# A change to a kernel

A Trainium2 kernel in raw Bass. Each change is traced through the code before it is run; then its result is given, and at the end why.

## The inputs

From the reference program:

~~~python
kernel_name = 'mk_xattn_ffn_d2_seqx_r8_412e62'
~~~

The reference program's inputs, by name, type and shape:

~~~text
x: float32 [8, 128, 256]
ctx_2048: float32 [8, 128, 256]
L0_xattn_encoding: float32 [2, 1, 1, 256, 8]
L0_xattn_Wq: float32 [128, 128]
L0_xattn_bq: float32 [128]
L0_xattn_Wk: float32 [128, 128]
L0_xattn_bk: float32 [128]
L0_xattn_Wv: float32 [128, 128]
L0_xattn_bv: float32 [128]
L0_xattn_Wm: float32 [128, 128]
L0_xattn_bm: float32 [128]
L0_ffn_router_weight: float32 [16, 256]
L0_ffn_e_bias: float32 [16]
L0_ffn_w_up: float32 [16, 256, 128]
L0_ffn_w_down: float32 [16, 128, 256]
L0_ffn_shared_up: float32 [256, 512]
L0_ffn_shared_down: float32 [512, 256]
L1_xattn_Wq: float32 [256, 256]
L1_xattn_Wk: float32 [256, 256]
L1_xattn_Wv: float32 [256, 256]
L1_ffn_W: float32 [256, 256]
L1_ffn_bias: float32 [256]
L1_ffn_rw1: float32 [64, 256]
L1_ffn_rb1: float32 [64]
L1_ffn_rw2: float32 [32, 64]
L1_ffn_rb2: float32 [32]
L1_ffn_A: float32 [16, 16, 256]
L1_ffn_B: float32 [16, 256, 16]
L1_ffn_gates: float32 [16]
~~~

## The kernel

This version passes the check below. Parts that the changes do not touch are left out, as marked.

~~~python
import itertools
import math
from contextlib import ExitStack
import numpy as np
import concourse.bass as bass
from concourse import mybir
F32 = mybir.dt.float32
BF16 = mybir.dt.bfloat16
I32 = mybir.dt.int32
ALU = mybir.AluOpType
ACT = mybir.ActivationFunctionType
AX_X = mybir.AxisListType.X
P = 128
NB = 8
D = 256
HD = 8
LN_EPS = 1e-5
RMS_EPS = 1e-6
SCALE = HD ** -0.5
TERMS = 6
ROWS = 64
MAX_ROW = 46
VROW = 40
QUADS = 4
SETS = 3
PAIRS = 8
NE = 16
INTER = 128
SHARED = 512
NCH = NE + SHARED // INTER
TOK = NB * P
HALF = TOK // 2
RH = 64
# ... lines 34 to 56 left out
def build(nc, t, out):
    with ExitStack() as ctx:
        def sb(name, shape, dt=F32):
            return ctx.enter_context(nc.sbuf_tensor(name, shape, dt))
        def sem(name):
            return ctx.enter_context(nc.semaphore(name))
        psum = ctx.enter_context(nc.psum_tensor("psum", [P, 8, 512], F32))
# ... lines 64 to 70 left out
        xn = [sb(f"xn{i}", [P, D]) for i in range(2)]
# ... lines 72 to 90 left out
        vt = [sb(f"vt{i}", [P, 2, 16, VROW]) for i in range(2)]
# ... lines 92 to 102 left out
        xnT = low_flat[:, 0:2 * TOK].rearrange("p (f n) -> p f n", f=2)
# ... lines 104 to 111 left out
        before = sb("before", [P, P], BF16)
# ... lines 113 to 137 left out
        xT1 = sb("xT1", [P, 2, P])
        sq = sb("sq", [P, 2 * D])
# ... lines 140 to 152 left out
        nrb1 = sb("nrb1", [2 * RH, 2])
        eh = sb("eh", [2 * RH, HALF // 2])
        zh = sb("zh", [2 * RH, HALF // 2])
# ... lines 156 to 168 left out
        misc_full = sem("misc_full")
        misc_free = sem("misc_free")
        st_full = sem("st_full")
        exp_done = sem("exp_done")
        pv_done = sem("pv_done")
# ... lines 174 to 208 left out
        wide_done = sem("wide_done")
# ... lines 210 to 213 left out
        x_copied = sem("x_copied")
# ... lines 215 to 245 left out
        stacked_v = sem("stacked_v")
# ... lines 247 to 262 left out
        def misc(u):
            return psum[:, 4 + (u % 3 if u < A_END else u % 2), :]
# ... lines 265 to 281 left out
        def tile_w(n, t_):
            at = 2 * (n % 2) + t_
# ... lines 284 to 293 left out
        def gather_buf(b, k):
            at = (2 * b + k) * D + (2 * b + k >= NB) * (NCH - NE) * INTER
# ... lines 296 to 331 left out
        for use_ in PROLOGUE:
            PRO_AT[use_] = N_PRO
            N_PRO += banks_of(use_)
        A_AT, A_END = {}, N_PRO
        for b_ in range(NB):
# ... lines 337 to 340 left out
        def first_use(start, uses, steps, flags, b):
            if isinstance(b, int):
                return start + sum(count(uses, steps, flags, x) for x in range(b))
            per = count(uses, steps, flags, 1)
            return start + count(uses, steps, flags, 0) - per + per * b
        CHUNK = NCH // 4
        FFN_IN = 16 * (2 * 4 + 2)
        B_EARLY = 6
# ... lines 349 to 358 stand in the diff
            return B_END + C_PRO.index((kind, b)) + 1
# ... lines 360 to 408 stand in the diff
            return ((0, 1, 2, 3), (4, 5), (6, 7))[n]
        def dh_cols(n):
            return (slice(0, 2 * P), slice(0, P), slice(P, 2 * P))[n]
        def xt_bank(b):
            return psum[:, 4 + b % 2, :]
        wm_bank, lg_bank, rank_bank = psum[:, 6, 0:D], psum[:, 7, 0:NB * NE], psum[:, 6, 0:P + NE]
# ... lines 415 to 433 left out
        def take_third(eng, par, tens=slice(0, 2)):
# ... lines 435 to 588 left out
        def _(pe):
# ... lines 590 to 676 left out
            def a_use(use, bank, u):
                kind, b = use[0:2]
                late = any(u == A_AT["v+wm", x] + 3 for x in range(NB - 1))
# ... lines 680 to 700 left out
            for b in range(NB):
                for spot in range(2 * PAIRS):
                    step = spot // 2
# ... lines 704 to 715 left out
            def transposes(blocks, bank):
                for n, blk in enumerate(blocks):
                    last = nc.tensor.transpose(bank[:, n * P:(n + 1) * P], blk, eye[:])
                last.then_inc(misc_full, 1)
# ... lines 720 to 815 left out
            for n in range(2 * N_SHARED):
# ... lines 817 to 819 left out
                if n in (3, 4):
# ... lines 821 to 827 stand in the diff
            def d_use(kind, n, bank):
                if kind == "dxT":
                    pe.wait_ge(xn_ready, 3 * NB + n + 1)
                    transposes([d_xn(n)[:, f * P:(f + 1) * P] for f in range(2)], bank)
# ... lines 832 to 838 stand in the diff
                            last = nc.tensor.matmul(bank[RH * (i % 2):RH * (i % 2) + RH, at:at + P], w1[:, f, :],
                                                    xnT[:, f, b * P:(b + 1) * P], start=(f == 0), stop=(f == 1))
                    last.then_inc(misc_full, 1)
                else:
                    pe.wait_ge(silu_done, 1 + 2 * n)
                    for j in range(4):
# ... lines 845 to 864 stand in the diff
                elif kind == "qT":
                    transposes([qkn[:, 0, f * P:(f + 1) * P] for f in range(2)], bank)
                elif kind == "v":
# ... lines 868 to 870 left out
                    last.then_inc(misc_full, 1)
# ... lines 872 to 874 left out
            def scores_c(b, k):
                par = b % SETS
                pe.wait_ge(exp_done, NB * PAIRS + b * C_STEPS + k)
                if k == 0:
                    for half in range(2):
                        pe.wait_ge(keys_c[par][half], 16 * (b // SETS + 1))
                        if b:
# ... lines 882 to 889 stand in the diff
                            at, rows = 2 * pp + ch, slice(ROWS * s, ROWS * s + ROWS)
                            last = nc.tensor.matmul(exp_buf(k)[:, s, at * P:(at + 1) * P],
# ... lines 892 to 895 left out
            def pv_c(b, par, k):
                pe.wait_ge(exp_done, NB * PAIRS + b * C_STEPS + k + 2)
                if k % 2 == 0:
                    pe.wait_ge(pv_free, NB + 2 * b + k // 2 + 1)
                v = vt[par][:].rearrange("m a h r -> m (a h) r")
                for pp in range(2):
                    for j in range(4):
                        h = 4 * pp + j
                        at = 4 * (j % 2) + 2 * pp + j // 2
                        g = 2 * (k % 2) + pp
                        last = nc.tensor.matmul(pv_bank(k // 2)[32 * j:32 * j + 32, g * P:(g + 1) * P],
                                                v[:, 8 * k + h, 8:40], prob[k % 2][:, at * P:(at + 1) * P],
                                                start=True, stop=True)
                last.then_inc(pv_done, 1)
# ... lines 910 to 959 left out
            def place_queries(part, made):
                pe.wait_ge(made, NB + 1)
                for g, kp in itertools.product(range(4), range(2)):
                    rows = slice(32 * g, 32 * g + 32)
                    last = nc.tensor.matmul(psum[:, 4 + g, kp * D:(kp + 1) * D],
                                            place[rows, part, 16 * kp:16 * kp + 16, :].rearrange("c l t -> c (l t)"),
                                            parts[0][rows, 0, part, :], start=(part == 0 and kp == 0), stop=(part == 2),
                                            skip_group_check=True)
# ... lines 968 to 974 stand in the diff
            pe.wait_ge(relu_done, 3 * N_SHARED)
            pro_use("xT", 1)
            pro_use("q", 1)
            pe.wait_ge(misc_free, pro_gone("q", 0))
            pe.wait_ge(y_out, TILE_PAIRS)
            pro_use("qT", 0)
# ... lines 981 to 983 left out
            place_queries(1, mid_done)
# ... lines 985 to 1031 stand in the diff
                if b >= 2:
                    pe.wait_ge(wt_done, b - 1)
                    pe.wait_ge(result, min(b - 1, N_RAW))
# ... lines 1035 to 1039 left out
            def delta(b):
                pe.wait_ge(wt_done, b + 1)
                for f in range(2):
# ... lines 1043 to 1071 stand in the diff
                    flip_wxa(b + 1)
                delta(b)
        @block.scalar
        def _(act):
            def exps(b, k):
                act.wait_ge(st_full, b * PAIRS + k + 1)
                nc.scalar.activation(prob[(b * PAIRS + k) % 3][:], exp_buf(k).rearrange("p a n -> p (a n)"), ACT.Exp,
                                     scale=SCALE).then_inc(exp_done, 1)
            def first_parts(b):
# ... lines 1081 to 1083 left out
                nc.scalar.copy(parts[b % 2][:, :, 0, :], qk[:]).then_inc(hi_done, 1)
            def second_parts(b):
                act.wait_ge(rest_done, b + 1)
                nc.scalar.copy(parts[b % 2][:, :, 1, :], qk_rest[:]).then_inc(mid_done, 1)
            def take_values(b):
                u = A_AT["v+wm", b - 1]
                act.wait_ge(misc_full, u + 1)
                if b >= 2:
                    act.wait_ge(pv_done, QUADS * (b - 1))
# ... lines 1093 to 1126 left out
            def activate(c, g):
# ... lines 1128 to 1130 left out
                nc.scalar.activation(rel[n % 2][:, 0:width], psum[:, n % 2, 0:width], ACT.Relu).then_inc(relu_done, 1)
# ... lines 1132 to 1140 left out
            nc.scalar.activation(sc[:], sc[:], ACT.Exp, scale=-1.0).then_inc(sig_ready, 1)
            def square_keys(p):
                act.wait_ge(k_full, p + 1)
                nc.scalar.activation(k_squares(p), psum[:, p, :], ACT.Square).then_inc(k_squared, 1)
                nc.scalar.copy(k_flat(p), psum[:, p, :]).then_inc(k_raw, 1)
# ... lines 1146 to 1151 left out
            def keys_mid(p):
                act.wait_ge(k_rest, p + 1)
                nc.scalar.copy(k_parts(p)[:, :, 1, :], qk_rest[:]).then_inc(k_mid, 1)
# ... lines 1155 to 1174 left out
            for n in range(TILE_PAIRS):
                if n + 1 < TILE_PAIRS:
                    take_weights(n + 1)
                wide = len(tiles_of(n)) * P
                act.wait_ge(u_full, n + 1)
                nc.scalar.activation(rel[n % 2][:, 0:wide], psum[:, n % 2, 0:wide], ACT.Relu).then_inc(r_done, 1)
                act.wait_ge(r_done, n + 1)
                nc.scalar.activation(act2[n % 2][:, 0:wide], rel[n % 2][:, 0:wide], ACT.Square).then_inc(s_done, 1)
# ... lines 1183 to 1191 left out
            def squares(b, full, bank):
                act.wait_ge(misc_full, full)
                nc.scalar.activation(sq[:, 0:D], bank[:, 0:D], ACT.Square).then_inc(sq_done, 1)
            def guess_roots(b):
                act.wait_ge(ss_ready, b + 1)
                nc.scalar.activation(log_s[:], ss[b % 2][:], ACT.Ln, bias=eps_v[:, b:b + 1], scale=1.0
                                     ).then_inc(log_done, 1)
                act.wait_ge(log_done, 2 * b + 1)
                nc.scalar.activation(guess[b % 2][:, 0, :], log_s[:], ACT.Exp, bias=lead[:], scale=-0.5
                                     ).then_inc(log_done, 1)
                act.wait_ge(log_done, 2 * b + 2)
                nc.scalar.activation(guess[b % 2][:, 1, :], guess[b % 2][:, 0, :], ACT.Square).then_inc(guessed, 1)
            def first_parts_c(full, bank, par, gone):
                act.wait_ge(misc_full, full)
                if gone == 0:
                    act.wait_ge(placed, 4)
                elif gone is not None:
                    act.wait_ge(parts_c[par], gone * 48)
                nc.scalar.copy(parts[par][:, 0, 0, :], bank[:, 0:D]).then_inc(hi_done, 1)
# ... lines 1211 to 1216 stand in the diff
                               ).then_inc(stacked_a, 1)
            def pro_split(b):
                act.wait_ge(parts_out[b], parts_count(NB - 2 + b))
                first_parts_c(pro_full("qT", b), pro_bank("qT", b), b, None)
                second_parts_c(pro_gone("qT", b), b)
            squares(0, pro_full("q", 0), pro_bank("q", 0))
            guess_roots(0)
            squares(1, pro_full("q", 1), pro_bank("q", 1))
            pro_split(0)
            guess_roots(1)
# ... lines 1227 to 1248 stand in the diff
                nc.scalar.activation(ln_log[:, blocks], ln_v[:, blocks], ACT.Ln).then_inc(ln_step, 1)
                act.wait_ge(ln_step, 3 * j + 1)
                nc.scalar.activation(ln_g[:, 0, blocks], ln_log[:, blocks], ACT.Exp, bias=lead[:], scale=-0.5
                                     ).then_inc(ln_step, 1)
                act.wait_ge(ln_step, 3 * j + 2)
                nc.scalar.activation(ln_g[:, 1, blocks], ln_g[:, 0, blocks], ACT.Square).then_inc(ln_step, 1)
# ... lines 1255 to 1309 stand in the diff
            take_wxa(1)
            gap_exp(1)
# ... lines 1312 to 1314 left out
        def _(pool):
            steps = Steps(pool, pool_step)
            def rotate(ready):
                pool.wait_ge(misc_free, ready)
# ... lines 1319 to 1325 left out
            def negate(ready, half):
                pool.wait_ge(misc_free, ready)
# ... lines 1328 to 1335 left out
            nc.gpsimd.memset(vt[1][:], 0.0).then_inc(init, 1)
# ... lines 1337 to 1366 left out
            for b in range(NB):
# ... lines 1368 to 1371 left out
                if b + 3 < NB:
                    rotate(A_AT["k", b + 3] + 1)
                    rest(b + 3, (b + 3) % 2)
                    if b + 4 < NB:
                        pool.wait_ge(misc_free, PRO_AT["q", 2] + 1 if b == 0 else A_AT["q", b + 2] + 1)
# ... lines 1377 to 1426 left out
            for b in range(NB):
                pool.wait_ge(xn_ready, 3 * NB + b + 1)
# ... lines 1429 to 1435 stand in the diff
        def _(dve):
            steps = Steps(dve, dve_step)
            def rsqrt(o, var, scale, eps, n, work=None):
                v, a = work or (rs_v[:, 0:n], rs_a[:, 0:n])
                steps.then(nc.vector.tensor_scalar(v, var, scale * ROOT_GAIN ** 2,
# ... lines 1441 to 1474 left out
            def factors(ten, bank):
# ... lines 1476 to 1479 left out
                last.then_inc(misc_free, 1)
# ... lines 1481 to 1483 left out
            def row_max(pair, s, bank):
                half, p4 = pair // 4, pair % 4
                nc.vector.tensor_reduce(mx[:, half, :, 4 * s + p4:4 * s + p4 + 1],
                                        bank.rearrange("n (b m) -> n b m", b=2), AX_X, ALU.max).then_inc(misc_free, 1)
            def take_maxT(half, bank):
                nc.vector.tensor_copy(mT[:, half, :], bank.bitcast(BF16)[0:24, 0:D]).then_inc(misc_free, 1)
# ... lines 1490 to 1493 left out
            def flip(b):
                dve.wait_ge(pv_done, b * QUADS + QUADS)
# ... lines 1496 to 1713 left out
            def take_turned(n):
                dve.wait_ge(t_full, n + 1)
                nc.vector.tensor_copy(tile_xT(n), psum[:, 6 + n % 2, :]).then_inc(t_done, 1)
            def take_tile_y(n):
# ... lines 1718 to 1720 left out
                nc.vector.tensor_copy(used(tile_y(n), n), used(psum[:, 2 + n % 2, :], n)).then_inc(y_out, 1)
            def add_experts(first, n):
                for b in range(first, first + n):
                    dve.wait_ge(gathered[b], 32)
                for k in range(2):
                    for b in range(first, first + n):
                        last = nc.vector.scalar_tensor_tensor(
                            out=xall[:, b, :], in0=gather_buf(b, k), scalar=weight[:, k, b:b + 1], in1=xall[:, b, :],
                            op0=ALU.mult, op1=ALU.add)
                    steps.then(last)
            def attend_norm(first, n, added=False):
                if not added:
                    add_experts(first, n)
                steps.then(bn_stats_of(first, n))
                for b in range(first, first + n):
                    last = nc.vector.bn_aggr(mv[:, b, :], stats[:, b, :])
                steps.then(last)
                steps.then(nc.vector.tensor_scalar(eps_v[:, first:first + n], mv[:, first:first + n, 1],
                                                   HD * RMS_EPS, HD * RMS_EPS * LN_EPS, ALU.mult, ALU.add))
            def center(b, par):
                nc.vector.tensor_scalar(xn[par][:], xall[:, b, :], mv[:, b, 0:1], None, ALU.subtract
                                        ).then_inc(xn_ready, 1)
# ... lines 1743 to 1748 left out
            def scale_keys(p):
                dve.wait_ge(k_raw, p + 1)
                nc.vector.tensor_tensor(heads(k_flat(p)), heads(k_flat(p)), rope_ab[:, 0, 0, 64 * p:64 * p + 64
                                        ].unsqueeze(2).broadcast_to((P, 64, HD)), ALU.mult).then_inc(k_scaled, 1)
# ... lines 1753 to 1762 left out
            def scale_queries(b, bank):
# ... lines 1764 to 1769 left out
                nc.vector.tensor_tensor(heads(qkn[:, 0]), heads(bank[:, 0:D]),
                                        rs[:].unsqueeze(2).broadcast_to((P, 32, HD)), ALU.mult).then_inc(misc_free, 1)
            def c_use(kind, par, bank, b):
                if kind == "xT":
                    nc.vector.tensor_copy(xT1[:], bank[:, 0:D].rearrange("p (f n) -> p f n", f=2)
# ... lines 1775 to 1785 stand in the diff
                    dve.wait_ge(lo_done, NB + b)
                    if b == 0:
                        dve.wait_ge(k_lo, CTX_PAIRS)
                    nc.vector.tensor_tensor(qk_rest[:, 0, :], bank[:, 0:D], parts[par][:, 0, 0, :], ALU.subtract
                                            ).then_inc(misc_free, 1)
                elif kind == "v":
                    nc.vector.tensor_copy(vt[par][:].rearrange("m a h r -> m (a h) r")[:, :, 8:16],
                                          bank[:, 0:D].rearrange("m (h d) -> m h d", d=HD)).then_inc(misc_free, 1)
                else:
                    nc.vector.tensor_tensor(rows_of(b), bank[:, 0:D], rows_of(b), ALU.add).then_inc(misc_free, 1)
            def divide_c(b, i):
                dve.wait_ge(pv_done, NB * QUADS + b * C_STEPS + 2 * (i + 1))
# ... lines 1798 to 1807 left out
            def c_pro(use):
                dve.wait_ge(misc_full, pro_full(*use))
                c_use(use[0], use[1] % 2, pro_bank(*use), use[1])
            def stack_placed(g):
                dve.wait_ge(placed, g + 1)
                nc.vector.tensor_copy(qstk[0][:, 2 * g:2 * g + 2, :].rearrange("p k n -> p (k n)"), psum[:, 4 + g, :]
                                      ).then_inc(stacked_v, 1)
# ... lines 1815 to 1836 left out
            attend_norm(1, 1)
            center(1, 1)
            sum_squares(0)
            c_pro(("xT", 1))
            scale_queries(0, pro_bank("q", 0))
# ... lines 1842 to 1859 stand in the diff
                for b in range(first, first + n):
                    last = nc.vector.bn_aggr(mv[:, b, :], stats[:, b, :])
                steps.then(last)
                nc.vector.tensor_scalar(ln_v[:, blocks], mv[:, blocks, 1], float(HD), HD * LN_EPS, ALU.mult, ALU.add
                                        ).then_inc(ln_ready, 1)
            def ln_roots(j, first, n):
                blocks = slice(first, first + n)
                dve.wait_ge(ln_step, 3 * j + 3)
                steps.then(nc.vector.tensor_tensor(rs_a[:, blocks], ln_v[:, blocks], ln_g[:, 1, blocks], ALU.mult))
                steps.then(nc.vector.scalar_tensor_tensor(out=rstd[:, blocks], in0=rs_a[:, blocks], scalar=3 * HD / KAPPA,
# ... lines 1870 to 1896 stand in the diff
                nc.vector.tensor_tensor(top_i[:, 0:4], top[1][:, 0:4], top[0][:, 0:4], ALU.subtract
                                        ).then_inc(gap_done, 1)
            def weights_of(c):
                h0, h1 = hot[0][:, 0:4, :], hot[1][:, 0:4, :]
                dve.wait_ge(egap_done, c + 1)
                steps.then(nc.vector.tensor_scalar(top[0][:, 0:4], top_i[:, 0:4], 1.0, None, ALU.add))
                steps.then(nc.vector.reciprocal(top[0][:, 0:4], top[0][:, 0:4]))
                steps.then(nc.vector.tensor_tensor(top[1][:, 0:4], top_i[:, 0:4], top[0][:, 0:4], ALU.mult))
# ... lines 1905 to 1965 stand in the diff
                nc.vector.tensor_tensor(wxa[b % 4][:].rearrange("p (e r) -> p e r", e=NE),
                                        src[:, D:2 * D].rearrange("p (e r) -> p e r", e=NE),
                                        spread(comb[:, b, :], NE, D // NE), ALU.mult).then_inc(wxa_done, 1)
            def finish(b):
# ... lines 1970 to 1996 stand in the diff
    half, p4, s, d = np.meshgrid(np.arange(2), np.arange(4), np.arange(2), np.arange(HD), indexing="ij")
# ... lines 1998 to 2000 left out
    k_, s_, d_ = np.meshgrid(np.arange(PAIRS), np.arange(2), np.arange(HD), indexing="ij")
# ... lines 2002 to 2032 left out
    for s_ in range(2):
# ... lines 2034 to 2052 left out
~~~

## The check

Each version is built for the chip and then run in the instruction-level simulator with its race detector on. The run must end, and the outputs must be finite and agree with the reference within bounds. A version can fail by a data race, a semaphore race, a deadlock, NaN or inf, wrong values, a read of memory that it has not written, or a refusal by the build. The simulator fills memory that was never written with NaN and refuses most reads of bytes that still belong to an earlier tile.

## Change 1, to the kernel above

~~~diff
--- before.py
+++ after.py
@@ -349,10 +349,9 @@
         N_SHARED = NCH - NE
         SHARED_OF = ((0, 4), (4, 2), (6, 2))
         B_END = A_END
-        C_PRO = [("v", 0), ("xT", 0), ("q", 0), ("xT", 1), ("q", 1), ("qT", 0), ("qT", 1), ("xT", 2), ("q", 2)]
-        C_GONE = [("v", 0), ("xT", 0), ("xT", 1), ("q", 0), ("qT", 0), ("q", 1), ("qT", 1), ("xT", 2), ("q", 2)]
-        C_BANK = {("v", 0): 4, ("xT", 0): 5, ("q", 0): 6, ("xT", 1): 0, ("q", 1): 1, ("qT", 0): 2, ("xT", 2): 3,
-                  ("qT", 1): 2, ("q", 2): 4 + (B_END + 8) % 2}
+        C_PRO = [("v", 0), ("xT", 0), ("q", 0), ("xT", 1), ("q", 1), ("qT", 0), ("qT", 1)]
+        C_GONE = [("v", 0), ("xT", 0), ("xT", 1), ("q", 0), ("qT", 0), ("q", 1), ("qT", 1)]
+        C_BANK = {("v", 0): 4, ("xT", 0): 5, ("q", 0): 6, ("xT", 1): 0, ("q", 1): 1, ("qT", 0): 2, ("qT", 1): 2}
         def pro_bank(kind, b):
             return psum[:, C_BANK[kind, b], :]
         def pro_full(kind, b):
@@ -360,49 +359,45 @@
         def pro_gone(kind, b):
             return B_END + C_GONE.index((kind, b)) + 1
         C_STEPS = 4
-        AHEAD = {"v": 1, "o": -1, "xT": 3, "q": 3, "qT": 2}
-        D_EARLY = {(5, 5): ("dxT", 0), (5, 7): ("dxT", 1), (6, 1): ("dxT", 2), (6, 3): ("wide", 0), (6, 5): ("dxT", 3),
-                   (6, 7): ("dh", 0), (7, 1): ("wide", 1), (7, 3): ("dlg", 0), (7, 5): ("wide", 2)}
-        def c_uses(spot, o, m, t, pqk, late):
-            u = [("v",)] if m and spot == 0 else []
-            u += [("qT",)] if t and spot == 3 else []
-            u += [("o",)] if o and spot == 4 else []
-            u += [("xT",)] if pqk and spot == 5 else []
-            u += [("q",)] if pqk and spot == 7 else []
-            u += [D_EARLY[late, spot]] if (late, spot) in D_EARLY else []
-            return u
-        def c_flags(b):
-            return b > 0, b < NB - 1, b < NB - 2, b < NB - 3, b * (b > 4)
-        def c_index(flags, use):
-            return [x for spot in range(2 * C_STEPS) for x in c_uses(spot, *flags)].index(use)
         C_FIRST = B_END + len(C_PRO)
-        def c_base(b):
-            return first_use(C_FIRST, c_uses, C_STEPS, c_flags, b)
-        D_USES = [("dxT", 4), ("dxT", 5), ("dxT", 6), ("o",), ("dh", 1), ("dxT", 7), ("dh", 2), ("dlg", 1), ("wide", 7)]
-        LATE = [(s_, *use_) for s_ in (5, 6, 7) for spot_ in range(2 * C_STEPS) for use_ in c_uses(spot_, *c_flags(s_))]
-        LATE += [(NB, *use_) for use_ in D_USES]
-        C_LATE = c_base(5)
-        def slot_of(*use):
-            return next(key for key in LATE if key[1:] == use)
-        def late_full(key):
-            return C_LATE + LATE.index(key) + 1
-        def late_bank(key):
-            return misc(C_LATE + LATE.index(key))
-        def by_act(key):
-            return key[1] in ("dxT", "wide")
-        def gone_v(key):
-            assert not by_act(key)
-            return C_LATE + len([x for x in LATE[:LATE.index(key) + 1] if not by_act(x)])
-        def gone_a(key):
-            assert by_act(key)
-            return len([x for x in LATE[:LATE.index(key) + 1] if by_act(x)])
+        D_EARLY = {(5, 7): [("dxT", 0), ("dxT", 1)], (6, 1): [("dxT", 2), ("dxT", 3)], (6, 3): [("wide", 0)],
+                   (6, 5): [("dh", 0)], (7, 1): [("dlg", 0)], (7, 3): [("wide", 1)], (7, 5): [("dxT", 4), ("dxT", 5)],
+                   (7, 7): [("wide", 2)]}
+        def c_uses(b, spot):
+            u = [("v", b + 1)] if spot == 0 and b + 1 < NB else []
+            if b == 0:
+                u += {1: [("xT", 2)], 3: [("q", 2)], 6: [("qT", 2)]}.get(spot, [])
+            u += [("qT", b + 2)] if spot == 3 and 0 < b < NB - 2 else []
+            u += [("o", b - 1)] if spot == 4 and b else []
+            u += [("xT", b + 3)] if spot == 5 and b + 3 < NB else []
+            u += [("q", b + 3)] if spot == 7 and b + 3 < NB else []
+            return u + D_EARLY.get((b, spot), [])
+        D_USES = [("o", 7), ("dxT", 6), ("dh", 1), ("dxT", 7), ("dh", 2), ("dlg", 1), ("wide", 7)]
+        USES = [use_ for b_ in range(NB) for spot_ in range(2 * C_STEPS) for use_ in c_uses(b_, spot_)] + D_USES
+        def full(*use):
+            return C_FIRST + USES.index(use) + 1
+        def bank_of(*use):
+            return misc(C_FIRST + USES.index(use))
+        def by_act(use):
+            return use[0] in ("dxT", "wide", "v", "xT") and use != ("v", 1)
+        def gone_v(*use):
+            assert not by_act(use)
+            return C_FIRST + len([x for x in USES[:USES.index(use) + 1] if not by_act(x)])
+        def gone_a(*use):
+            assert by_act(use)
+            return len([x for x in USES[:USES.index(use) + 1] if by_act(x)])
+        def wait_gone(engine, use):
+            if by_act(use):
+                engine.wait_ge(x_copied, gone_a(*use))
+            else:
+                engine.wait_ge(misc_free, gone_v(*use))
         def d_xn(b):
-            return sq[:, (b - 6) * D:(b - 5) * D] if b >= 6 else xn[b % 2][:]
+            return sq[:, (b % 2) * D:(b % 2 + 1) * D] if b % 4 >= 2 else xn[b % 2][:]
         N_RAW = 3
         def raw(b):
             return prob[2][:, b * 2 * D:(b + 1) * 2 * D] if b < 2 else f32_of(qstk[2])[:, 0:2 * D]
         def wide_bank(b):
-            return late_bank((NB, "wide", 7)) if b == 7 else psum[:, b - N_RAW, :]
+            return bank_of("wide", 7) if b == 7 else psum[:, b - N_RAW, :]
         def delta_bank(b):
             return psum[:, 6 + b % 2, D:2 * D] if b < N_RAW else wide_bank(b)[:, 0:D]
         def dh_blocks(n):
@@ -821,7 +816,7 @@
                     pe.wait_ge(owner_ready, 1)
                     experts.extend(counted(mybir.EngineType.PE, 16 * (n - 3), min(16 * (n - 2), TILES)))
             def products_wide(b, bank):
-                pe.wait_ge(x_copied, gone_a(slot_of("dxT", b)))
+                pe.wait_ge(x_copied, gone_a("dxT", b))
                 for f in range(2):
                     last = nc.tensor.matmul(bank, xnT[:, f, b * P:(b + 1) * P], wd[:, f, :], start=(f == 0), stop=(f == 1))
                 return last
@@ -832,7 +827,7 @@
                 elif kind == "wide":
                     products_wide(n, bank).then_inc(misc_full, 1)
                 elif kind == "dh":
-                    pe.wait_ge(x_copied, gone_a(slot_of("dxT", dh_blocks(n)[-1])))
+                    pe.wait_ge(x_copied, gone_a("dxT", dh_blocks(n)[-1]))
                     for i, b in enumerate(dh_blocks(n)):
                         at = dh_cols(n).start + i // 2 * P
                         for f in range(2):
@@ -845,20 +840,21 @@
                         last = nc.tensor.matmul(bank[:, j * NE:(j + 1) * NE], eh[:, (j // 2) * P:(j // 2 + 1) * P],
                                                 w2[:, j % 2, :], start=True, stop=True)
                     last.then_inc(misc_full, 1)
-            def wait_bank(key):
-                i = LATE.index(key)
+            def wait_bank(use):
+                i = USES.index(use)
                 if i < 2:
-                    pe.wait_ge(misc_free, C_LATE + i - 1)
-                elif by_act(LATE[i - 2]):
-                    pe.wait_ge(x_copied, gone_a(LATE[i - 2]))
+                    pe.wait_ge(misc_free, C_FIRST + i - 1)
                 else:
-                    pe.wait_ge(misc_free, gone_v(LATE[i - 2]))
-            def c_use(kind, b, par, bank, x_taken):
+                    wait_gone(pe, USES[i - 2])
+            def c_use(kind, b, bank):
                 if kind == "xT":
                     pe.wait_ge(xn_ready, 2 * NB + b + 1)
-                    transposes([xn[par][:, f * P:(f + 1) * P] for f in range(2)], bank)
+                    transposes([xn[b % 2][:, f * P:(f + 1) * P] for f in range(2)], bank)
                 elif kind == "q":
-                    pe.wait_ge(misc_free, x_taken)
+                    if b < 2:
+                        pe.wait_ge(misc_free, pro_gone("xT", b))
+                    else:
+                        wait_gone(pe, ("xT", b))
                     for f in range(2):
                         last = nc.tensor.matmul(bank[:, 0:D], xT1[:, f, :], wc[:, f, 0:D], start=(f == 0), stop=(f == 1))
                     last.then_inc(misc_full, 1)
@@ -882,8 +878,9 @@
                             pe.wait_ge(queries_c[par][half], 16 * ((b + SETS - 1) // SETS))
                 if b == 0 and k < 2:
                     pe.wait_ge(stacked_a, k + 1)
-                    pe.wait_ge(stacked_v, k + 1)
-                    pe.wait_ge(misc_free, pro_gone("q", 1) if k == 0 else pro_gone("xT", 2))
+                    pe.wait_ge(misc_free, pro_gone("q", 1) if k == 0 else pro_gone("qT", 1))
+                if b == 0 and k % 2:
+                    pe.wait_ge(stacked_v, k // 2 + 1)
                 for pp in range(2):
                     for ch in range(2):
                         for s in range(2):
@@ -968,7 +965,7 @@
                     if part == 2 and kp == 1:
                         last.then_inc(placed, 1)
             def pro_use(kind, b):
-                c_use(kind, b, b % 2, pro_bank(kind, b), pro_gone("xT", b))
+                c_use(kind, b, pro_bank(kind, b))
             pro_use("v", 0)
             pro_use("xT", 0)
             pro_use("q", 0)
@@ -985,47 +982,22 @@
             place_queries(2, lo_done)
             pe.wait_ge(misc_free, pro_gone("q", 1))
             pro_use("qT", 1)
-            pro_use("xT", 2)
             pe.wait_ge(r_done, TILE_PAIRS)
             scores_c(0, 0)
-            pro_use("q", 2)
-            def slot_c(b0, i, shape):
-                b = b0 + 2 * i
-                o, m, t2, pqk, late = flags = c_flags(shape)
-                n = 0
+            def ring(*use):
+                wait_bank(use)
+                (d_use if use[0] in ("dxT", "wide", "dh", "dlg") else c_use)(*use, bank_of(*use))
+            for b in range(NB):
                 for spot in range(2 * C_STEPS):
                     step = spot // 2
                     if spot % 2:
-                        pv_c(b, b0 % 2, step)
+                        pv_c(b, b % 2, step)
                     elif step < C_STEPS - 1:
                         scores_c(b, step + 1)
-                    elif m:
+                    elif b + 1 < NB:
                         scores_c(b + 1, 0)
-                    for kind, *what in c_uses(spot, *flags):
-                        u = c_base(b) + n
-                        if late:
-                            key = (b, kind, *what)
-                            wait_bank(key)
-                            if what:
-                                d_use(kind, what[0], late_bank(key))
-                            else:
-                                c_use(kind, b + AHEAD[kind], 0, late_bank(key), 0)
-                            continue
-                        pe.wait_ge(misc_free, u - 1)
-                        c_use(kind, b + AHEAD[kind], (b0 + AHEAD[kind]) % 2, misc(c_base(b0) + n), u)
-                        n += 1
-            slot_c(0, 0, 0)
-            for b in range(1, 5):
-                slot_c(b, 0, 1)
-            for b in (5, 6, 7):
-                slot_c(b, 0, b)
-            def ring(*use):
-                key = (NB, *use)
-                wait_bank(key)
-                if use[0] == "o":
-                    c_use("o", NB - 1, 1, late_bank(key), 0)
-                else:
-                    d_use(*use, late_bank(key))
+                    for use in c_uses(b, spot):
+                        ring(*use)
             def wide(b):
                 products_wide(b, wide_bank(b)).then_inc(wide_done, 1)
             def flip_wxa(b):
@@ -1043,29 +1015,27 @@
                     last = nc.tensor.matmul(delta_bank(b), wxaT[b % 2][:, f, :], wb[:, f, :],
                                             start=(f == 0 and b < N_RAW), stop=(f == 1), skip_group_check=True)
                 last.then_inc(delta_done, 1)
-            ring("dxT", 4)
-            ring("dxT", 5)
-            ring("dxT", 6)
-            ring("o")
+            ring("o", 7)
             pe.wait_ge(exp_done, NB * (PAIRS + C_STEPS) + 1)
             wide(3)
+            ring("dxT", 6)
             ring("dh", 1)
-            wide(4)
             ring("dxT", 7)
             ring("dh", 2)
-            wide(5)
+            wide(4)
             ring("dlg", 1)
             pe.wait_ge(pv_free, 3 * NB + 2)
             flip_wxa(0)
             flip_wxa(1)
             delta(0)
             delta(1)
+            wide(5)
             wide(6)
             flip_wxa(2)
             flip_wxa(3)
             delta(2)
+            delta(3)
             ring("wide", 7)
-            delta(3)
             flip_wxa(4)
             for b in range(4, NB):
                 if b + 1 < NB:
@@ -1211,6 +1181,14 @@
             def second_parts_c(gone, par):
                 act.wait_ge(misc_free, gone)
                 nc.scalar.copy(parts[par][:, 0, 1, :], qk_rest[:, 0, :]).then_inc(mid_done, 1)
+            def take_xT_c(b):
+                act.wait_ge(misc_full, full("xT", b))
+                nc.scalar.copy(xT1[:], bank_of("xT", b)[:, 0:D].rearrange("p (f n) -> p f n", f=2)).then_inc(x_copied, 1)
+            def take_v_c(b):
+                act.wait_ge(misc_full, full("v", b))
+                act.wait_ge(pv_done, NB * QUADS + (b - 1) * C_STEPS)
+                nc.scalar.copy(vt[b % 2][:].rearrange("m a h r -> m (a h) r")[:, :, 8:16],
+                               bank_of("v", b)[:, 0:D].rearrange("m (h d) -> m h d", d=HD)).then_inc(x_copied, 1)
             def stack_placed(g):
                 act.wait_ge(placed, g + 1)
                 nc.scalar.copy(qstk[0][:, 2 * g:2 * g + 2, :].rearrange("p k n -> p (k n)"), psum[:, 4 + g, :]
@@ -1227,22 +1205,17 @@
             for g in (0, 2):
                 stack_placed(g)
             pro_split(1)
-            squares(2, pro_full("q", 2), pro_bank("q", 2))
-            guess_roots(2)
             def silu_exp(n):
-                key = slot_of("dh", n)
-                act.wait_ge(misc_full, late_full(key))
-                nc.scalar.activation(eh[:, dh_cols(n)], late_bank(key)[:, dh_cols(n)], ACT.Exp, bias=nrb1[:, 1:2], scale=-1.0
+                act.wait_ge(misc_full, full("dh", n))
+                nc.scalar.activation(eh[:, dh_cols(n)], bank_of("dh", n)[:, dh_cols(n)], ACT.Exp, bias=nrb1[:, 1:2], scale=-1.0
                                      ).then_inc(eh_done, 1)
             def take_dxT(b):
-                key = slot_of("dxT", b)
-                act.wait_ge(misc_full, late_full(key))
-                nc.scalar.copy(xnT[:, :, b * P:(b + 1) * P], late_bank(key)[:, 0:D].rearrange("p (f n) -> p f n", f=2)
+                act.wait_ge(misc_full, full("dxT", b))
+                nc.scalar.copy(xnT[:, :, b * P:(b + 1) * P], bank_of("dxT", b)[:, 0:D].rearrange("p (f n) -> p f n", f=2)
                                ).then_inc(x_copied, 1)
             def take_wide(b):
-                key = slot_of("wide", b)
-                act.wait_ge(misc_full, late_full(key))
-                nc.scalar.copy(raw(b), late_bank(key)).then_inc(x_copied, 1)
+                act.wait_ge(misc_full, full("wide", b))
+                nc.scalar.copy(raw(b), bank_of("wide", b)).then_inc(x_copied, 1)
             def guess_ln(j, first, n):
                 blocks = slice(first, first + n)
                 act.wait_ge(ln_ready, j + 1)
@@ -1255,55 +1228,65 @@
             def gap_exp(c):
                 act.wait_ge(gap_done, c + 1)
                 nc.scalar.activation(top_i[:, 0:4], top_i[:, 0:4], ACT.Exp).then_inc(egap_done, 1)
-            def slot_c(b0, i, shape):
-                b = b0 + 2 * i
-                o, m, t2, pqk, late = flags = c_flags(shape)
+            for b in range(NB):
                 for k in range(C_STEPS):
                     act.wait_ge(st_full, NB * PAIRS + b * C_STEPS + k + 1)
                     nc.scalar.activation(prob[k % 2][:], exp_buf(k).rearrange("p a n -> p (a n)"), ACT.Exp,
                                          scale=SCALE).then_inc(exp_done, 1)
-                    if shape == 5 and k == 3:
-                        guess_ln(0, 0, 4)
-                        take_dxT(0)
-                    if shape == 6 and k == 0:
-                        take_dxT(1)
-                    if shape == 6 and k == 1:
-                        take_dxT(2)
-                    if shape == 6 and k == 2:
-                        take_wide(0)
-                    if shape == 6 and k == 3:
-                        take_dxT(3)
-                    if shape == 7 and k == 0:
-                        silu_exp(0)
-                    if shape == 7 and k == 1:
-                        take_wide(1)
-                    if shape == 7 and k == 3:
-                        take_wide(2)
-                        gap_exp(0)
-                    if t2 and k == 0 and shape:
-                        squares(b + 2, c_base(b), misc(c_base(b0) - 1))
-                        guess_roots(b + 2)
-                    if t2 and k == 2:
-                        n = c_index(flags, ("qT",))
-                        first_parts_c(c_base(b) + n + 1, misc(c_base(b0) + n), b0 % 2, (b0 + 1) // 2)
-                    if t2 and k == 3:
-                        second_parts_c(c_base(b) + c_index(flags, ("qT",)) + 1, b0 % 2)
-            slot_c(0, 0, 0)
-            for b in range(1, 5):
-                slot_c(b, 0, 1)
-            for b in (5, 6, 7):
-                slot_c(b, 0, b)
+                    if k == 0:
+                        if b == 1:
+                            second_parts_c(gone_v("qT", 2), 0)
+                        if 0 < b < NB - 2:
+                            squares(b + 2, full("q", b + 2), bank_of("q", b + 2))
+                            guess_roots(b + 2)
+                        if b == 6:
+                            take_dxT(0)
+                            take_dxT(1)
+                        if b == 7:
+                            guess_ln(1, 4, 2)
+                    if k == 1:
+                        if b + 1 < NB and by_act(("v", b + 1)):
+                            take_v_c(b + 1)
+                        if b == 6:
+                            take_dxT(2)
+                            take_dxT(3)
+                        if b == 0 and by_act(("xT", 2)):
+                            take_xT_c(2)
+                    if k == 2:
+                        if b == 0:
+                            squares(2, full("q", 2), bank_of("q", 2))
+                            guess_roots(2)
+                        if b == 5:
+                            guess_ln(0, 0, 4)
+                        if 0 < b < NB - 2:
+                            first_parts_c(full("qT", b + 2), bank_of("qT", b + 2), b % 2, (b + 1) // 2)
+                        if b >= 6:
+                            take_wide(b - 6)
+                        if b == 7:
+                            gap_exp(0)
+                    if k == 3:
+                        if b == 0:
+                            first_parts_c(full("qT", 2), bank_of("qT", 2), 0, 0)
+                        elif b < NB - 2:
+                            second_parts_c(gone_v("qT", b + 2), b % 2)
+                        if b + 3 < NB and by_act(("xT", b + 3)):
+                            take_xT_c(b + 3)
+                        if b == 6:
+                            silu_exp(0)
+                        if b == 7:
+                            take_dxT(4)
+                            take_dxT(5)
+                            take_wide(2)
             def take_wxa(b):
                 act.wait_ge(wt_full, b + 1)
                 if b >= 2:
                     act.wait_ge(delta_done, b - 1)
                 nc.scalar.copy(wxaT[b % 2][:], psum[:, 6 + b % 2, 0:D].rearrange("p (f n) -> p f n", f=2)
                                ).then_inc(wt_done, 1)
-            guess_ln(1, 4, 3)
-            for b in range(4, 7):
-                take_dxT(b)
+            guess_ln(2, 6, 1)
+            guess_ln(3, 7, 1)
+            take_dxT(6)
             silu_exp(1)
-            guess_ln(2, 7, 1)
             take_dxT(7)
             silu_exp(2)
             take_wxa(0)
@@ -1429,7 +1412,7 @@
                 last = nc.gpsimd.tensor_tensor(xall[:, b, :], xall[:, b, :], rows[:, 4 * NE:4 * NE + D], ALU.add)
                 if b < N_RAW:
                     steps.then(last)
-                    pool.wait_ge(x_copied, gone_a(slot_of("wide", b)))
+                    pool.wait_ge(x_copied, gone_a("wide", b))
                     last = nc.gpsimd.tensor_tensor(xall[:, b, :], xall[:, b, :], raw(b)[:, 0:D], ALU.add)
                 last.then_inc(based, 1)
         @block.vector
@@ -1775,11 +1758,12 @@
                                           ).then_inc(misc_free, 1)
                 elif kind == "q":
                     sum_squares(b)
-                    if b == 2:
-                        attend_norm(3, 1)
-                    elif 3 <= b < 7:
+                    if b < 7:
                         attend_norm(b + 1, 1)
                         center(b + 1, (b + 1) % 2)
+                    else:
+                        dve.wait_ge(misc_free, gone_v("o", 3))
+                        ln_stats(0, 4)
                     scale_queries(b, bank)
                 elif kind == "qT":
                     dve.wait_ge(hi_done, NB + b + 1)
@@ -1842,18 +1826,16 @@
             add_shared(2)
             sum_squares(1)
             c_pro(("qT", 0))
+            add_experts(2, 1)
             scale_queries(1, pro_bank("q", 1))
-            add_experts(2, 1)
-            c_pro(("qT", 1))
             for g in (1, 3):
                 stack_placed(g)
+            c_pro(("qT", 1))
             attend_norm(2, 1, added=True)
             center(2, 0)
-            c_pro(("xT", 2))
-            c_pro(("q", 2))
-            def late_wait(key):
-                dve.wait_ge(misc_full, late_full(key))
-                return late_bank(key)
+            def filled(*use):
+                dve.wait_ge(misc_full, full(*use))
+                return bank_of(*use)
             def ln_stats(first, n):
                 blocks = slice(first, first + n)
                 steps.then(bn_stats_of(first, n))
@@ -1870,27 +1852,26 @@
                                                           in1=ln_g[:, 0, blocks], op0=ALU.subtract, op1=ALU.mult,
                                                           reverse0=True))
             def ln_normalize(b):
-                if 2 <= b < 6:
-                    dve.wait_ge(misc_full, late_full(slot_of("dxT", b - 2)))
+                if b >= 4:
+                    dve.wait_ge(misc_full, full("dxT", b - 4))
                 nc.vector.tensor_scalar(d_xn(b), xall[:, b, :], mv[:, b, 0:1], rstd[:, b:b + 1], ALU.subtract, ALU.mult
                                         ).then_inc(xn_ready, 1)
             def silu(n):
-                key, at = slot_of("dh", n), dh_cols(n)
+                at = dh_cols(n)
                 dve.wait_ge(eh_done, n + 1)
-                nc.vector.tensor_scalar(zh[:, at], late_bank(key)[:, at], nrb1[:, 0:1], None, ALU.add
+                nc.vector.tensor_scalar(zh[:, at], bank_of("dh", n)[:, at], nrb1[:, 0:1], None, ALU.add
                                         ).then_inc(misc_free, 1)
                 steps.then(nc.vector.tensor_scalar(eh[:, at], eh[:, at], 1.0, None, ALU.add))
                 steps.then(nc.vector.reciprocal(eh[:, at], eh[:, at]))
                 nc.vector.tensor_tensor(eh[:, at], eh[:, at], zh[:, at], ALU.mult).then_inc(silu_done, 1)
             def picks(n):
-                key = slot_of("dlg", n)
-                bank = late_wait(key)
+                bank = filled("dlg", n)
                 lg = sel_s[:, 0:4, :]
                 h0, h1 = hot[0][:, 0:4, :], hot[1][:, 0:4, :]
                 row = rows[:, NE:2 * NE].unsqueeze(1).broadcast_to((P, 4, NE))
                 nc.vector.tensor_tensor(lg, bank[:, 0:4 * NE].rearrange("p (b e) -> p b e", e=NE), row, ALU.add
                                         ).then_inc(misc_free, 1)
-                dve.wait_ge(misc_free, gone_v(key))
+                dve.wait_ge(misc_free, gone_v("dlg", n))
                 pick(h0, top[0][:, 0:4], lg, 4, NE)
                 drop(lg, h0)
                 pick(h1, top[1][:, 0:4], lg, 4, NE)
@@ -1905,61 +1886,41 @@
                 steps.then(nc.vector.tensor_tensor(h0, h0, spread(top[0][:, 0:4], 4, NE), ALU.mult))
                 steps.then(nc.vector.tensor_tensor(h1, h1, spread(top[1][:, 0:4], 4, NE), ALU.mult))
                 steps.then(nc.vector.tensor_tensor(comb[:, 4 * c:4 * c + 4, :], h0, h1, ALU.add))
-            def slot_c(b0, i, shape):
-                b = b0 + 2 * i
-                o, m, t2, pqk, late = flags = c_flags(shape)
-                if pqk and not b:
-                    center(b + 3, (b0 + 1) % 2)
-                n = 0
+            for b in range(NB):
                 for spot in range(2 * C_STEPS):
                     if spot in (3, 7):
                         divide_c(b, spot // 7)
-                    for kind, *what in c_uses(spot, *flags):
-                        if late:
-                            key = (b, kind, *what)
-                            if kind == "dh":
-                                pass
-                            elif kind == "dlg":
-                                picks(0)
-                            elif not by_act(key):
-                                if kind == "v":
-                                    dve.wait_ge(pv_done, NB * QUADS + b * C_STEPS)
-                                c_use(kind, (b0 + AHEAD[kind]) % 2, late_wait(key), b + AHEAD[kind])
-                            continue
-                        dve.wait_ge(misc_full, c_base(b) + n + 1)
-                        if kind == "v" and shape:
-                            dve.wait_ge(pv_done, NB * QUADS + b * C_STEPS)
-                        c_use(kind, (b0 + AHEAD[kind]) % 2, misc(c_base(b0) + n), b + AHEAD[kind])
-                        n += 1
-                    if shape == 5 and spot == 0:
-                        ln_stats(0, 4)
-                    if shape == 5 and spot == 4:
+                    if b == 5 and spot == 3:
                         ln_roots(0, 0, 4)
                         ln_normalize(0)
                         ln_normalize(1)
-                    if shape == 6 and spot == 0:
+                    if b == 7 and spot == 0:
+                        ln_roots(1, 4, 2)
+                        ln_normalize(4)
+                        ln_normalize(5)
+                    for kind, n in c_uses(b, spot):
+                        if by_act((kind, n)) or kind == "dh":
+                            continue
+                        if kind == "dlg":
+                            picks(n)
+                            continue
+                        if kind == "v" and b:
+                            dve.wait_ge(pv_done, NB * QUADS + b * C_STEPS)
+                        c_use(kind, n % 2, filled(kind, n), n)
+                    if b == 5 and spot == 4:
                         ln_normalize(2)
-                    if shape == 6 and spot == 2:
                         ln_normalize(3)
-                    if shape == 7 and spot == 1:
+                    if b == 7 and spot == 4:
+                        weights_of(0)
+                    if b == 6 and spot == 4:
                         silu(0)
-                    if shape == 7 and spot == 4:
-                        dve.wait_ge(misc_free, gone_v((7, "o")))
-                        ln_stats(4, 3)
-                        weights_of(0)
-                        ln_roots(1, 4, 3)
-                        for next_ in range(4, 7):
-                            ln_normalize(next_)
-            slot_c(0, 0, 0)
-            for b in range(1, 5):
-                slot_c(b, 0, 1)
-            for b in (5, 6, 7):
-                slot_c(b, 0, b)
+                        dve.wait_ge(misc_free, gone_v("o", 5))
+                        ln_stats(4, 2)
             def weigh(b):
                 if b >= N_RAW:
-                    dve.wait_ge(wide_done, b - N_RAW + 1) if b < 7 else dve.wait_ge(misc_full, late_full((NB, "wide", 7)))
+                    dve.wait_ge(wide_done, b - N_RAW + 1) if b < 7 else dve.wait_ge(misc_full, full("wide", 7))
                 else:
-                    dve.wait_ge(x_copied, gone_a(slot_of("wide", b)))
+                    dve.wait_ge(x_copied, gone_a("wide", b))
                 if b >= 4:
                     dve.wait_ge(wt_full, b - 3)
                 src = raw(b) if b < N_RAW else wide_bank(b)
@@ -1970,27 +1931,30 @@
                 dve.wait_ge(delta_done, b + 1)
                 dve.wait_ge(based, b + 1)
                 nc.vector.tensor_tensor(xall[:, b, :], delta_bank(b), xall[:, b, :], ALU.add).then_inc(result, 1)
-            weigh(0)
-            c_use("o", 1, late_wait((NB, "o")), NB - 1)
-            dve.wait_ge(misc_free, gone_v((NB, "o")))
+            dve.wait_ge(misc_free, gone_v("o", 6))
+            ln_stats(6, 1)
+            c_use("o", 1, filled("o", 7), 7)
+            dve.wait_ge(misc_free, gone_v("o", 7))
             ln_stats(7, 1)
-            weigh(1)
-            weigh(2)
-            ln_roots(2, 7, 1)
+            ln_roots(2, 6, 1)
+            ln_normalize(6)
+            ln_roots(3, 7, 1)
             ln_normalize(7)
             silu(1)
             silu(2)
-            weigh(3)
+            weigh(0)
+            weigh(1)
             picks(1)
             finish(0)
             finish(1)
             weights_of(1)
-            weigh(4)
+            for b in range(2, 6):
+                weigh(b)
             finish(2)
-            weigh(5)
             weigh(6)
+            finish(3)
             weigh(7)
-            for b in range(3, NB):
+            for b in range(4, NB):
                 finish(b)
 def layouts(inp):
     a = {k: np.asarray(v) for k, v in inp.items()}
~~~

### Trace

1. The hunks in order.
 - C_PRO/C_GONE/C_BANK: drop ("xT",2) and ("q",2); seven prologue uses remain, in banks 4, 5, 6, 0, 1, 2, 2.
 - Schedule: one `USES` list replaces `c_uses` by shape and `LATE`. `by_act` sends dxT, wide, v (except v1) and xT drains to ScalarE on `x_copied`; the rest use `misc_free`.
 - `d_xn`: blocks 2, 3, 6, 7 live in `sq`; blocks 0, 1, 4, 5 in `xn`.
 - PE: `wait_bank` for every ring use; `c_use("q")` waits for its xT; `scores_c` waits change at b == 0; the tail is reordered.
 - ScalarE: `take_xT_c`, `take_v_c`; new per-step order; four `guess_ln` groups.
 - Pool: only the key name changes.
 - VectorE: prologue order, the main loop and the tail change.

2. Ring parity. B_END is A_END + N_B, and `misc(u)` gives bank 4 + u % 2 for u ≥ A_END. C_FIRST = B_END + 7. USES for b=0: v1, xT2, q2, qT2, xT3, q3 (indices 0-5). b=1: v2, qT3, o0, xT4, q4 (6-10). b=2: v3, qT4, o1, xT5, q5 (11-15). b=3: v4, qT5, o2, xT6, q6 (16-20). b=4: v5, qT6, o3, xT7, q7 (21-25). b=5: v6, qT7, o4, dxT0, dxT1 (26-30). b=6: v7, dxT2, dxT3, wide0, o5, dh0 (31-36). b=7: dlg0, wide1, o6, dxT4, dxT5, wide2 (37-42). D_USES: o7, dxT6, dh1, dxT7, dh2, dlg1, wide7 (43-49).

3. Does `full` match the `misc_full` order? The PE loop calls `ring` in that list order, and the tail runs o7, dxT6, dh1, dxT7, dh2, dlg1, wide7. That is the D_USES order, so each `full` value is met by its own use.

4. Does `gone_v` match the VectorE drain order? Non-ACT uses: v1, q2, qT2, q3, qT3, o0, q4, qT4, o1, q5, qT5, o2, q6, qT6, o3, q7, qT7, o4, o5, dh0, dlg0, o6, o7, dh1, dh2, dlg1. VectorE skips dh in the loop. dh0 is drained by `silu(0)` at b=6, spot 4, but in the list dh0 is at spot 5, after o5 at spot 4. The loop body runs `c_use` for o5 first, then `silu(0)`, so the order holds. Next come dlg0 (7,1), o6 (7,4), then o7, silu(1), silu(2), picks(1): it matches.

5. Does `gone_a` match the ScalarE order? The ACT list: xT2(1), xT3(2), v2(3), xT4(4), v3(5), xT5(6), v4(7), xT6(8), v5(9), xT7(10), v6(11), dxT0(12), dxT1(13), v7(14), dxT2(15), dxT3(16), wide0(17), wide1(18), dxT4(19), dxT5(20), wide2(21), dxT6, dxT7.
 ScalarE: b=0 k=1 takes xT2, k=3 takes xT3. b=1 k=1 v2, k=3 xT4. This continues to b=4 k=3 xT7; b=5 k=1 v6. At b=6, k=0 takes dxT0 and dxT1, k=1 takes v7 and then dxT2, dxT3, k=2 wide0. At b=7, k=2 wide1, k=3 dxT4, dxT5, wide2. The order matches.

6. Bank waits. Use i shares a bank with i-2. For i < 2 the wait is `misc_free >= C_FIRST + i - 1`: for v1, C_FIRST-1, six of seven prologue drains; for xT2, all seven. Banks 4 and 5 also hold `placed` data, which `stack_placed` reads: g=0 (bank 4) and g=2 (bank 6) by ScalarE, g=1 (bank 5) and g=3 (bank 7) by VectorE. v1 writes bank 4 or 5 at (0, spot 0), after `scores_c(0,1)`. That call waited `stacked_a >= 2`. Its `misc_free >= pro_gone("qT",1)` is C_FIRST, and VectorE now runs `stack_placed(1)`, `stack_placed(3)` before `c_pro(("qT",1))`. So all four stacks are past when v1 starts, given in-order completion of the VectorE increments. `scores_c(0,0)` waits for `stacked_a >= 1` and `pro_gone("q",1)`.

7. `scores_c(0,k)` reads qstk[0] slices for step k. `stack_placed(g)` fills pairs 2g, 2g+1, so step k reads g=k if pairs are 2k, 2k+1. For k=0: stacked_a ≥ 1 (g=0). For k=1: stacked_a ≥ 2, stacked_v ≥ 1 (g=1). k=2: g=2, already guaranteed by stacked_a ≥ 2. k=3: stacked_v ≥ 2. All four steps are covered.
 Which PSUM banks `exp_buf(k)` uses is left out. k=0 waits q1's drain (bank 1), k=1 waits qT1's drain (bank 2). Formerly k=1 waited xT2, in bank 3, now unused. Consistent with pairs 0-1 and 2-3.

8. xT1 is one buffer. xT2 is copied by ScalarE at b=0 k=1. Must it wait for the matmul of q1 to have read xT1? q1's matmul is before scores_c(0,0) on PE; `full("xT",2)` comes after it on PE, whose matmuls complete in order. For xT3, the transposes follow q2's matmul on PE likewise. q3 waits `x_copied >= 2`. Closed.

9. `xn` buffers. xT2 reads xn[0], waiting `xn_ready >= 2*NB + 3`. `center(2,0)` ends the prologue. `center(3,1)` comes in c_use q2, which VectorE runs after `misc_full >= full("q",2)`; xT1's transposes are long past. `center(4,0)` in q3, after xT2. xn_ready counts: c2 gives 2NB+3, c3 +4, in order to c7 in q6. xT7 waits 3NB. ln_normalize(0) writes xn[0] at b=5 spot 3: xT6 read it earlier, and VectorE waited q7's full. ln_normalize(1) writes xn[1], read by xT7, before q7: closed.
 `attend_norm(3,1)` formerly had `center(3)` at slot 0; now center(3) is in q2. `mv[3]` steps.then closes it.

10. `sq` reuse. ScalarE `squares` writes sq[:,0:D]; VectorE `sum_squares` reads it. ln_normalize(2) writes sq[:,0:256] at b=5 spot 4, after sum_squares(7) on VectorE in q7. squares(7) runs at b=5 k=0 on ScalarE. Yet q7 is at (4,7), and VectorE drains it with sum_squares(7) waiting sq_done. Can `squares(7)` be reached? ScalarE at b=5 k=0 waits st_full of (5,0), issued by PE at (4,6). Yes. ln_normalize(6) writes sq[:,0:D] after waiting full("dxT",2); 7 likewise; 4 and 5 wait dxT0, dxT1. Closed.

11. Does q7's branch deadlock? `misc_free >= gone_v("o",3)`: o3 precedes q7 on VectorE. Fine. `ln_stats(0,4)` increments ln_ready to 1; the second, (4,2) at b=6, needs o5 drained: just issued. Then (6,1), (7,1). guess_ln j 0..3 match the ln_roots.
 ln_log and ln_v slices are disjoint by block.

12. Wait cycle around b=0. PE: pv_c(0,0) at spot 1 waits exp_done 2; then ring xT2. ScalarE at k=1 waits st_full(1), exp, then xT2. PE spot 2 scores_c(0,2) waits exp_done k=2, i.e. two exps; spot 3 pv_c step 1 needs exp_done 3... `exp_done >= NB*PAIRS + k + 2` with k=0 is 2 total. An offset by one exists for `sc` exp or gap; the constant "NB*(PAIRS+C_STEPS)+1" shows an extra 1 counted. So pv_c(0,0) needs the exp of step 0 only. scores_c(0,1) needs one offset plus zero exps. Consistent.
 Spot 3: pv_c(1), q2 waiting xT2 copied at k=1. ScalarE k=1 exp needs scores_c(0,1) only, then full("xT",2). Fine. ScalarE k=2: exp, squares(2) waits full("q",2) at spot 3, before scores_c(0,3) at spot 4. guess_roots(2) waits ss_ready from VectorE's q2. Then k=3: exp, first_parts_c(qT2) needs full qT2 at spot 6, which is after scores_c(1,0). scores_c(1,0) waits exp_done for NB*PAIRS+4, met by the exp of step 2. Fine. qT2 needs qkn from VectorE q2's scale: fine.

13. VectorE at b=0: spot 3 divide_c(0,0) waits pv_done; q2; spot 6 qT2 waits `hi_done >= NB+3`, from ScalarE k=3, and `lo_done >= NB+2`. Then spot 7 divide_c(0,1), q3. ScalarE at b=1 k=0 first takes exp of (1,0), then second_parts_c(gone qT2), squares(3). PE at spot 7: pv_c(0,3), then q3 after xT3's copy. xT3 is at spot 5 and q3 at spot 7, with ScalarE copying at k=3 after first_parts(qT2). qT2 full is index 3, xT3 is index 4?

14. Step 2 needs correction: spot order for b=0 is v1(0), xT2(1), q2(3), xT3(5), qT2(6), q3(7). So the indices are xT3=3, qT2=4, with the same counts. The PE wait for qT2 is q2's drain (index 2), and for q3 is xT3's copy. ScalarE k=3 waits qT2 first and xT3 after; PE needs neither xT3's copy nor qT2's drain for qT2. Closed.

15. first_parts_c(…, 0, 0) has gone == 0, so it waits `placed >= 4`, covering parts[0] being read by place_queries. For b=1, gone=1 waits parts_c[1] ≥ 48. pro_split(1) wrote parts[1]; its outgoing DMA is the one counted. parts[0] for b=2 (qT4): gone 1, qT2's DMA. Consistent with (b+1)//2.

16. vt: v1 goes to vt[1] by VectorE in b=0; with A-phase reads past. v2 (ScalarE, b=1 k=1) writes vt[0], waiting pv_done NB*QUADS + 4, all of b=0. pv_c(2) must wait v2's landing, and pv_c shows only exp_done and pv_free. Order: pv_c(2,0) needs exp (2,0), which ScalarE issues after v2's copy at b=1 k=1, and exp_done increments in order on that strict FIFO queue. For v1, pv_c(1,0) on PE waits pv_free ≥ NB+3, which divide_c(0,0) satisfies, at b=0 spot 3 on VectorE, after v1's drain at spot 0. Also wait_bank of q2 (index 2) waits v1's gone. Closed.

17. prob[2] as raw(0), raw(1): C uses prob[k%2] only. raw(2) is qstk[2], 7 % 3 = 1, 6 % 3 = 0, 5 % 3 = 2: batch 5's queries, read by scores_c(5). take_wide(2) runs after the full of wide2 at (7,7). Closed.

18. dxT copies into xnT (`low_flat`) began at b=5 k=3 formerly, now b=6 k=0. dh0 at (6,5) waits dxT3's copy at k=1. silu_exp(0) at b=6 k=3; silu(0) on VectorE at spot 4 waits eh_done 1: PE (6,5) is issued before (6,6)'s scores_c(7,0). exp (6,3) needs scores_c(6,3) at spot 4. VectorE does not drain pv_bank until spot 7's divide_c; pv_c(6,2) at spot 5 waits pv_free ≥ NB+2·6+2, i.e. divide_c(5,1). Fine. dlg0 at (7,1) waits silu_done 1.

19. weights_of(0) at b=7 spot 4 waits egap_done from ScalarE k=2: gap_done comes from picks(0) at spot 1. ln_roots(1) at (7,0) waits guess_ln(1) at b=7 k=0: fine. dxT4 waits xn_ready 3NB+5. `rs_a` and `top` reuse is ordered on VectorE.

20. Tail banks. wide(3) writes bank 0, wide(4) bank 1, wide(5) bank 2, wide(6) bank 3. wide(3) waits the last exp. Are banks 2 and 3 exp_buf too? That same exp_done covers them. delta(3) uses wide_bank(3) with start False after weigh(3) read; flip_wxa(3) waits for wxa_done. VectorE weighs 0, 1, picks(1), finish 0, 1, weights_of(1), 2..5. weigh(4), weigh(5) wait wt_full 1, 2 and wide 4, 5; PE reaches wide(5) after delta(1), before needing weigh(4). weigh(2) waits x_copied. flip_wxa(2) waits `result >= 1`, flip_wxa(3) `result >= 2`: finish(0), finish(1) are before. delta(2) needs take_wxa(2), which waits delta_done 1. finish(2) follows weigh(5): fine. weigh(6) waits wt_full 3, wide(6). finish(3) needs delta(3), now before ring wide7; weigh(7) needs wide7, wt_full 4. flip_wxa(4) waits result ≥ 3. No cycle.

21. wide7 ring index 49: its bank is 4 or 5, previous use dh2 (index 47), drained by silu(2). picks(1) precedes finish(0), so dlg1 is drained. Later weights_of(1) needs gap_exp(1), which ScalarE runs after take_wxa(1); that needs wt_full 2 from flip_wxa(1), needing weigh(1), before picks(1). Closed.

22. Weighing. No printed line yields a fault. The riskiest new access is ScalarE's write of vt in `take_v_c`, which PE reads without a direct wait; the FIFO `exp_done` after it closes it. The remaining risk sits in left-out lines: `exp_buf` banks and the `sum_squares` guard. The forecast is a pass.

Verdict before the run: it passes the check (chance of passing: 70 in 100).

### Result

The version passed the check. It also gave the right result on a Trainium2 chip.

## Why change 1 passed

A near version deadlocked:

~~~text
DeadlockException: Deadlock detected!
simulate(): machine quiescent with 29 timeline(s) still parked — deadlock:
  core 0 I-3470: parked on SemWait { wait: SyncWait { sync_type: semaphore, id: 111, ant_name: Some("misc_free"), wait_mode: sem_ge_imm, wait_value: Some(199), wait_reg: None }, receive_overhead_ns: 12 }
  core 0 I-402: parked on SemWait { wait: SyncWait { sync_type: semaphore, id: 179, ant_name: Some("result"), wait_mode: sem_ge_imm, wait_value: Some(1), wait_reg: None }, receive_overhead_ns: 0 }
[cut]
~~~

From that version to this one:

~~~diff
--- before.py
+++ after.py
@@ -1263,4 +1263,6 @@
                         if b >= 6:
                             take_wide(b - 6)
+                        if b == 7:
+                            gap_exp(0)
                     if k == 3:
                         if b == 0:
@@ -1275,5 +1277,4 @@
                             take_dxT(4)
                             take_dxT(5)
-                            gap_exp(0)
                             take_wide(2)
             def take_wxa(b):
@@ -1898,6 +1899,4 @@
                         ln_normalize(4)
                         ln_normalize(5)
-                    if b == 7 and spot == 3:
-                        weights_of(0)
                     for kind, n in c_uses(b, spot):
                         if by_act((kind, n)) or kind == "dh":
@@ -1912,4 +1911,6 @@
                         ln_normalize(2)
                         ln_normalize(3)
+                    if b == 7 and spot == 4:
+                        weights_of(0)
                     if b == 6 and spot == 4:
                         silu(0)
~~~

It holds because `gap_exp(0)` runs in ScalarE's `k == 2` step, ahead of `take_dxT(4)` and `take_dxT(5)`, and `weights_of(0)` runs at spot 4 after that spot's `c_uses` have drained `o6`.

In the near version `weights_of(0)` stood at spot 3 and waited `egap_done` 1. `gap_exp(0)` came after `take_dxT(5)`, which waits `full("dxT", 5)`. In `USES`, dxT5 is index 41, and index 39 is `("o", 6)`, so `wait_bank` makes PE wait `misc_free >= gone_v("o", 6)`. VectorE drains `o6` only at spot 4, behind the blocked `weights_of(0)`. The cycle is VectorE, ScalarE, PE, VectorE.

The message's `misc_free` 199 is likely this PE wait: `gone_v("o", 6)` is C_FIRST + 22, which would make C_FIRST 177, though its base is left out. The `result` 1 wait is likely downstream, since `finish(0)` is never reached.

By the code, either move alone breaks the cycle (not run). The deciding rule comes from the code: each engine's program order plus the two-bank ring.

The trace in hindsight. The forecast was right. Step 19 decided it, naming "egap_done from ScalarE k=2" with `gap_done` from `picks(0)`. It did not trace dxT5's dependence on `o6`, the tight link.

Step 2 is false: "v1, xT2, q2, qT2, xT3, q3". The order is v1, xT2, q2, xT3, qT2, q3; step 14 corrects it. Its "B_END is A_END + N_B" is false too: the printed line is `B_END = A_END`. No later step rests on the difference.

Step 12 is false: "An offset by one exists for `sc` exp or gap". Those increment `sig_ready` and `egap_done`. The constant `NB * (PAIRS + C_STEPS) + 1` shows an extra `exp_done` count, whose source is not printed. Its "two exps" for `scores_c(0,2)` is then one.

Steps 7, 10 and 12 rested on left-out lines (`exp_buf`, `sum_squares`, the extra count). The pass shows no fault there in this run.

To carry over. When a drain or a wait moves among engines that share a two-bank ring, follow the use two places earlier in the ring. Check that its drain does not sit, in its own engine's order, behind a wait that the engine that takes the later use feeds only after that take.
